# A change to a kernel

A Trainium2 kernel in raw Bass. Each change is traced through the code before it is run; then its result is given, and at the end why.

## The inputs

From the reference program:

~~~python
kernel_name = 'mk_conv_seq_d4_conv_nchw64_r4_4caf64'
~~~

The reference program's inputs, by name, type and shape:

~~~text
x: float32 [8, 16, 64, 64]
L0_conv_gn_w: float32 [16]
L0_conv_gn_b: float32 [16]
L0_conv_gate_w: float32 [16, 16]
L0_conv_gate_b: float32 [16]
L0_conv_upd_w: float32 [16, 16]
L0_conv_upd_b: float32 [16]
L1_conv_w1: float32 [96, 16]
L1_conv_g1: float32 [96]
L1_conv_b1: float32 [96]
L1_conv_m1: float32 [96]
L1_conv_v1: float32 [96]
L1_conv_wd: float32 [96, 1, 3, 3]
L1_conv_g2: float32 [96]
L1_conv_b2: float32 [96]
L1_conv_m2: float32 [96]
L1_conv_v2: float32 [96]
L1_conv_we: float32 [8, 16, 96]
L1_conv_g3: float32 [16]
L1_conv_b3: float32 [16]
L1_conv_m3: float32 [16]
L1_conv_v3: float32 [16]
L1_conv_wr: float32 [8, 16]
L1_conv_br: float32 [8]
L2_conv_w1: float32 [16, 16, 3, 3]
L2_conv_b1: float32 [16]
L2_conv_ow1: float32 [18, 16, 3, 3]
L2_conv_ob1: float32 [18]
L2_conv_g1: float32 [16]
L2_conv_be1: float32 [16]
L2_conv_w2: float32 [16, 16, 3, 3]
L2_conv_b2: float32 [16]
L2_conv_ow2: float32 [18, 16, 3, 3]
L2_conv_ob2: float32 [18]
L2_conv_g2: float32 [16]
L2_conv_be2: float32 [16]
L3_conv_centers1: float32 [16, 144]
L3_conv_gamma1: float32 [16]
L3_conv_beta1: float32 [16]
L3_conv_centers2: float32 [16, 144]
L3_conv_gamma2: float32 [16]
L3_conv_beta2: float32 [16]
~~~

## The kernel

This version passes the check below. Parts that the changes do not touch are left out, as marked.

~~~python
from contextlib import ExitStack
import numpy as np
import concourse.bass as bass
from concourse import mybir
F32 = mybir.dt.float32
I32 = mybir.dt.int32
BF16 = mybir.dt.bfloat16
ALU = mybir.AluOpType
ACT = mybir.ActivationFunctionType
AX = mybir.AxisListType
P = 128
B, C, H, W = 8, 16, 64, 64
N = H * W
CH = 512
NCH = N // CH
PIECE = N // 4
CR = CH // W
HID, NT = 96, B * 96 // P
Q = 32
NG3 = HID // Q
NGRP = B * NG3
E = 8
K = 9
PW = W + 2
PADN = PW * PW
XW = W + 4
XN = XW * XW
BLK = 16
BR = H // BLK
BPX = BR * W
QW = 16
NBK = 6
X0 = [0, 11, 22, 33, 44, 54]
WB = [11, 11, 10]
NU = len(WB)
HALO = 3
XQ = W + 2 * HALO
SLOTS = 4
NB = H // SLOTS
KR = K * SLOTS
ER = KR + 3
TW = 22
SX = W // 2
NM = NB // 2
GR = 2 * SLOTS
MROWS = GR + 2
KP = 16
ZROWS = 12
NCHUNK = NB // 2
CHUNKS = [(8 * c + 1 if c else 0, min(8 * c + 9, H)) for c in range(NCHUNK)]
CHUNK_ROWS = 9
XLIM, YLIM, XMID = 1.5, 1.0, 0.5
EPS = 1e-5
D2_EPS = 1e-12
REACH = 67
SPAN = REACH + 1
NG = 5
VEC = {}
# ... lines 59 to 65 left out
NVEC = sum(w for _, w in VEC.values())
WREP = {}
# ... lines 68 to 71 left out
NWREP = sum(w for _, w in WREP.values())
TENSOR_HALVES = ((0, 0), (1, 0), (1, 1), (2, 0), (3, 0), (4, 0), (4, 1), (5, 0), (5, 1))
VECTOR_HALVES = ((0, 1), (2, 1), (3, 1))
BLOCKS = (((1, 0), (1, 1)), ((2, 0), (2, 1)), ((3, 0), (3, 1)), ((4, 0), (4, 1)), ((5, 0), (5, 1)), (), (), (), ())
ROUTE_STEP, MIX_STEP = 7, 8
FIRST_TAP, SECOND_TAP = 3, 6
CONST = {}
# ... lines 79 to 81 left out
    CONST[name] = (sum(w for _, w in CONST.values()), width)
NCONST = sum(w for _, w in CONST.values())
# ... lines 84 to 86 left out
    def put(name, value):
        o, w = CONST[name]
        c[:, o:o + w] = value
# ... lines 90 to 112 left out
def build(nc, x, const, entries, vectors, weights, offset_weights, hidden_weights, out):
    with ExitStack() as ctx:
        SIZE = 53200
        arena = ctx.enter_context(nc.sbuf_tensor("arena", [P, SIZE], F32))
        taken = [0]
        def place(width, at=None):
            if at is None:
                at = taken[0]
                taken[0] += width
            assert at + width <= SIZE, (at, width)
            return at
        def ap(at, dims, p0=0, pn=P):
            return bass.AP(arena, at + p0 * SIZE, [[SIZE, pn]] + [list(d) for d in dims])
        def cols(at, n, p0=0, pn=P):
            return ap(at, [[1, n]], p0, pn)
        CON = place(NCONST)
        VE = place(NVEC)
        WR = place(NWREP)
        def con(name, i=0, n=None):
            o, w = CONST[name]
            return cols(CON + o + i, w if n is None else n)
        def vec(name, i=0, n=1, pn=P):
            o, _ = VEC[name]
            return cols(VE + o + i, n, 0, pn)
        SMALL = place(720)
        small_at = [SMALL]
        def small(n):
            small_at[0] += n
            assert small_at[0] <= SMALL + 720
            return small_at[0] - n
        MATS = place(2 * P + NT * P + NGRP * Q + NT * K * Q)
        W_GATE, W_UPD, W_HID = MATS, MATS + P, MATS + 2 * P
        W_OUT = W_HID + NT * P
        W_WIDE = place(4 * Q)
        W_DIAG = W_OUT + NGRP * Q
        W_MIX = MATS + 2 * K * Q
        W_GATE_X, W_UPD_X = W_DIAG, W_DIAG + P
        W_CONV = [MATS, W_DIAG]
        W_S64 = [W_OUT, W_DIAG + 2 * K * Q]
        assert 2 * K * Q <= (2 + NT) * P and K * 64 <= NGRP * Q and 2 * K * Q + K * 64 <= NT * K * Q
        BIG = taken[0]
        T_HID = [place(N) for _ in range(NT)]
        T_PAD = [place(PADN) for _ in range(4)]
        XIN = place(N)
        INS = ER * W
        GS = ER * TW
        RING = 3
        IN = BIG
        INK = 2 * KR * W
        IN_AT = (IN, IN + 2 * INS, IN + 2 * INS + INK)
        assert (NB - 1) % 3 == 0
        G = IN_AT[2] + INK
        YA = G + RING * 3 * GS
        XA = YA + N
        assert T_PAD[0] <= XA and XA + XN <= T_PAD[3]
        SAMP = XA + XN
        SPAR = 2 * GR * K * SX
        SR = GR * K * SX
        SE = SAMP + 2 * SPAR
        ZB = SE + 2 * 3 * SX
        ZROW = NBK * 64
        ZC = ZB + ZROWS * ZROW
        ZCB = CHUNK_ROWS * C
        ZCS = NBK * ZCB
        place(0, ZC + 2 * ZCS)
        XT = SAMP
        RAW = YA
        D1 = SAMP + SPAR
        NATS = 4 * CH
        assert 8 * CH <= SPAR and 2 * NATS <= min(N, SPAR)
        PROJ = T_PAD[3] + PADN - 2 * CH
        xt_d = nc.dram_tensor("columns", [2, XQ, 4, H, C], F32, kind="Internal").ap()
        off_d = nc.dram_tensor("offsets", [2, B * KP, H, W], F32, kind="Internal").ap()
        batch_d = nc.dram_tensor("offsets_by_batch", [B, NB, 2 * INS], F32, kind="Internal").ap()
        flag_d = nc.dram_tensor("reach", [P, 8], F32, kind="Internal").ap()
        psum = ctx.enter_context(nc.psum_tensor("psum", [P, 8, CH], F32))
        def ps(bank, off, n, pn=P):
            return psum[0:pn, bank, off:off + n]
        def ps_q(quadrant, bank):
            return psum[quadrant * Q:(quadrant + 1) * Q, bank, 0:CH]
        def ps_t(half, bank, off, n):
            return psum[half * 64:(half + 1) * 64, bank, off:off + n]
        def ap_ps(bank, dims, off=0):
            return bass.AP(psum, bank * CH + off, [[8 * CH, P]] + [list(d) for d in dims])
        def sem(name):
            return ctx.enter_context(nc.semaphore(name))
# ... lines 199 to 230 left out
        s_tp = sem("columns_turned")
        s_xta, s_xtv = sem("columns_copied_by_scalar"), sem("columns_copied_by_vector")
        s_xs = [sem("first_columns_stored"), sem("other_columns_stored")]
        s_zc = [sem("even_windows_loaded"), sem("odd_windows_loaded")]
        s_zv, s_za = sem("window_rows_spread_by_vector"), sem("window_rows_spread_by_scalar")
        s_cv, s_cve = sem("offset_products_ready"), sem("offsets_written")
        s_d1 = sem("offsets_bounded")
        s_ds = [sem(f"bounded_offsets_stored_{m}") for m in range(4)]
        s_in = [[sem(f"{axis}_offsets_loaded_{i}_of_three") for axis in "xy"] for i in range(3)]
        s_ar = [sem(f"offsets_arranged_{i}_of_four") for i in range(4)]
        s_u, s_nd, s_g = sem("offset_distances_ready"), sem("y_terms_ready"), sem("tent_products_ready")
        s_un, s_se = sem("samples_ready"), sem("samples_copied")
        s_ct, s_yc, s_yd = sem("rows_contracted"), sem("rows_copied"), sem("shared_rows_added")
        s_am, s_fd, s_fb = sem("reach_ready"), sem("reach_stored"), sem("reach_loaded")
        s_red = sem("chunk_reach_ready")
        s_rw, s_ro, s_rs, s_rp = (sem("far_weights_ready"), sem("far_offsets_spread"), sem("far_samples_ready"),
                                  sem("far_products_ready"))
        s_any, s_fc = sem("farthest_known"), sem("far_chain")
        s_nrm = sem("normed_relu_ready")
        s_dw3, s_cz = sem("distance_weights_ready"), sem("second_padding_cleared")
        s_sq, s_box = sem("squares_ready"), sem("box_sums_ready")
        s_dp, s_d2, s_dist = sem("distance_products_ready"), sem("squared_distances_ready"), sem("distances_ready")
        s_hp, s_ha, s_hv = sem("border_rows_moved"), sem("borders_by_scalar"), sem("borders_by_vector")
        s_x3, s_x3v = sem("second_input_by_scalar"), sem("second_input_by_vector")
        s_fin, s_res = sem("final_sums_ready"), sem("results_ready")
        block = ctx.enter_context(nc.Block())
        def conv_bank(m):
            return 4 if m % 2 == 0 else 0
        HALF = N // 2
        HALF_ROWS = H // 2 + 2
        def dw_bank(step):
            return 0 if (len(TENSOR_HALVES) - 1 - step) % 2 == 0 else 4
        def blocks_before(step):
            return 2 + sum(len(blocks) for blocks in BLOCKS[:step])
        XR = T_HID[4]
        WIDE = [(t, pair, half) for t, half in VECTOR_HALVES for pair in range(4)
                if any(n // (2 * NG3) == pair for n in range(4 * t, 4 * t + 4))]
        assert len(WIDE) <= 4
        def spread_pair(pair, half):
            return XR + (2 * pair + half) * CH
        STAT, MV, GV, NC_ = small(6 * NCH), small(4), small(4), small(4)
        ROUT = small(max(B, C))
        XSP = small(NCH)
        W_XS = small(B)
        BN = small(3 * NT)
        B2Q = small(2 * NG3)
        GB, GBN, UB = small(1), small(1), small(1)
        NBV = 2 * NT + 1 + NG3
        BV = small(NBV)
        BT2 = small(NT)
        S3, B3 = small(1), small(1)
        WDS = small(NT * K)
        XS = small(1)
        FM = small(4 * 4 * 8)
        FMAX = small(8)
        OB = small(2)
        OBQ = small(4)
        COUNT = small(1)
        ENTRY = small(6)
        LAST = small(1)
        C2 = small(2)
        T0, T1, T2, T3, T4, T5 = T_HID
        FSEL, FW = IN_AT[2], IN_AT[2] + P
        FO = FW + P
        FN = FO + 2 * BPX
        FTY, FTX, FROW, FACC = (FN + (2 + i) * BPX for i in range(4))
        FSUM = G
        FCONV = FSUM + 2 * K
        assert FACC + BPX <= G and FCONV + 2 * K * P <= YA
        FALL = IN_AT[1]
        FKEY = FALL + P * 8
        FHIT = FKEY + K * BLK
        FATTR = FHIT + K * BLK
        FREACH = FATTR + 6 * K * BLK
        FNUMBER = FREACH + 2 * K * BLK
        FTAP = FNUMBER + K * BLK
        assert FNUMBER + 5 * K * BLK <= IN_AT[2]
        REGION = 2 * CR
        RP = REGION + 2
        PAIRN = RP * PW
# ... lines 311 to 316 left out
        W_DT = [place(K * P, MATS), place(K * P, SAMP)]
        JUNK = [MATS + K * P, SAMP + K * P]
        assert (K + 2) * P <= (2 + NT) * P + NGRP * Q
        SPLIT = PW // 2 + 1
        def xa_rows(ch):
            return ap(XA + (ch * CR + 2) * XW + 2, [[XW, CR], [1, W]])
        def pad_rows(buf, row, col):
            return ap(buf + row * PW + col, [[PW, CR], [1, W]])
        def loaded(eng, at, low, high):
            return eng.value_load(cols(at, 1, 0, 1).bitcast(I32), min_val=low, max_val=high)
        def in_rows(n):
            return ER if n in (0, NB - 1) else KR
        def in_at(n, axis):
            return IN_AT[n % 3] + axis * in_rows(n) * W
        def in_count(L, n):
            return 64 * ((NB + 2 - n % 3) // 3 * L + n // 3 + 1)
        def arranged(L, n):
            return 32 * ((14 if n % 4 in (0, 3) else 12) * L + 3 * (n // 4 + 1) + (2 if n % 4 == 0 or n == NB - 1 else 0))
        def g_at(unit, d):
            return G + (unit % RING * 3 + d) * GS
        def z_at(row, blk):
            return ZB + (row - 1) % ZROWS * ZROW + blk * 64
        def fresh_rows(n):
            return (0 if n == 0 else SLOTS * n + 1), min(SLOTS * n + SLOTS + 1, H)
        def window_rows(n):
            first, end = fresh_rows(n)
            c = next(c for c, (a, b) in enumerate(CHUNKS) if a <= first < b)
            return c, ((0, 1), (1, end)) if n == 0 else ((first, end),)
        def spread_views(c, a, b, i):
            return (ap(z_at(a, 0) + i * C, [[64, NBK], [ZROW, b - a], [1, C]]),
                    ap(ZC + c % 2 * ZCS + (a - CHUNKS[c][0]) * C, [[ZCB, NBK], [C, b - a], [1, C]]))
        def spread_part(eng, c, a, b, i):
            return eng.tensor_scalar(*spread_views(c, a, b, i), con("image4", i, 1), None, ALU.mult)
        def turned_rows(g_, r, step):
            return (ap(XT + (4 * g_ + r) * C, [[step * C, 2], [H // 2 * C, B], [1, C]]),
                    ap_ps(g_, [[step * P, 2], [C, B], [1, C]], r * P))
        def row_parts(bank, s, rho, y, rows):
            return ((ap(YA + y * W + WB[0] * s, [[W, rows], [TW, 2], [1, WB[0]]]),
                     ap_ps(bank, [[SX, rows], [WB[0], 2], [1, WB[0]]], rho * SX)),
                    (ap(YA + y * W + 2 * TW + WB[2] * s, [[W, rows], [1, WB[2]]]),
                     ap_ps(bank, [[SX, rows], [1, WB[2]]], rho * SX + 2 * WB[0])))
        UNITS = NB * NU
        @block.sync
        def _(sp):
            for i in range(4):
                sp.dma_start(cols(XIN + i * PIECE, PIECE),
                             x.rearrange("b c h w -> (b c) (h w)")[:, i * PIECE:(i + 1) * PIECE]
                             ).then_inc(s_x[i], 16)
            sp.dma_start(cols(CON, NCONST), const).then_inc(s_const, 16)
            sp.dma_start(cols(VE, NVEC), vectors).then_inc(s_vec, 16)
            sp.dma_start(cols(WR, NWREP), weights).then_inc(s_wrep, 16)
            sp.dma_start(cols(W_HID, NT * P), hidden_weights).then_inc(s_hw, 16)
            sp.wait_ge(s_padz, 1)
            for first in (0, W + HALO):
                for r in range(2):
                    sp.dma_start(bass.AP(xt_d.tensor, (r * XQ + first) * 4 * H * C, [[H * C, 4 * HALO], [1, H * C]]),
                                 cols(T_PAD[3], H * C, 0, 4 * HALO)).then_inc(s_zp, 16)
            for pair in (0, 2):
                for ch in range(NCH):
                    sp.wait_ge(s_xsum, ch + 1)
                    sp.dma_start(cols(spread_pair(pair, ch // 4), CH, Q * (ch % 4), Q),
                                 cols(XIN + ch * CH, CH, Q * pair, Q)
                                 ).then_inc(s_xr0[ch // 4] if pair == 0 else s_xr2, 16)
            def store_offsets(L, m):
                sp.wait_ge(s_d1, 4 * L + m + 1)
                for axis in range(2):
                    for h in range(2):
                        sp.dma_start(bass.AP(off_d.tensor, axis * B * KP * N + (2 * m + h) * CH,
                                             [[N, 2 * KP], [2 * KP * N, 4], [1, CH]]),
                                     ap(D1 + m % 2 * NATS, [[CH, 4], [1, CH]], 64 * axis + Q * h, Q)
                                     ).then_inc(s_ds[m], 16)
            def arrange_batch(L, n):
# ... lines 389 to 391 left out
                elif L == 1:
                    sp.wait_ge(s_u, NB)
                def taps(ky, at, step, row, rows):
                    for axis in range(2):
                        sp.dma_start(bass.AP(batch_d.tensor, (2 * n * ER + axis * in_rows(n)) * W + at,
                                             [[2 * NB * INS, B], [step, 3], [1, rows * W]]),
                                     bass.AP(off_d.tensor, (axis * B * KP + 3 * (ky + 1)) * N + row * W,
                                             [[KP * N, B], [N, 3], [1, rows * W]])).then_inc(s_ar[n % 4], 16)
                for ky in (-1, 0, 1):
                    row = SLOTS * n - ky
# ... lines 402 to 445 left out
        def _(dve):
            v = nc.vector
            count = [0]
            def link(ins):
                count[0] += 1
                ins.then_inc(s_v, 1)
                dve.wait_ge(s_v, count[0])
            def chunk_stats(src, ch):
                return v.bn_stats(cols(STAT + 6 * ch, 6), cols(src + ch * CH, CH))
            def channel_stats(shift=None):
                link(v.bn_aggr(cols(MV, 2), cols(STAT, 6 * NCH)))
                if shift is not None:
                    link(v.tensor_tensor(cols(MV, 1), cols(MV, 1), shift, ALU.add))
                v.scalar_tensor_tensor(cols(MV + 1, 1), cols(MV, 1), cols(MV, 1), cols(MV + 1, 1), ALU.mult,
                                       ALU.add).then_inc(s_stat, 1)
# ... lines 461 to 494 left out
            def by_image(at, name, width):
                o, _ = CONST["same_image"]
                return v.tensor_tensor(ap(at, [[width, B], [1, width]]),
                                       ap(WR + WREP[name][0], [[0, B], [1, width]]),
                                       ap(CON + o, [[C, B], [0, width]]), ALU.mult)
# ... lines 500 to 547 left out
            def clip_hidden(t, half):
                first, end = (0, HALF_ROWS) if half == 0 else (HALF_ROWS, PW)
                dve.wait_ge(s_relu, NCH * t + (5 if half == 0 else NCH))
                part = cols(T_PAD[t % 4] + first * PW, (end - first) * PW)
                v.tensor_scalar(part, part, 6.0, None, ALU.min).then_inc(s_clip, 1)
            def clip_depthwise(step):
                t, half = TENSOR_HALVES[step]
                dve.wait_ge(s_dwa, 4 * step + 4)
                part = cols(T_HID[t] + half * HALF, HALF)
                v.tensor_scalar(part, part, 6.0, None, ALU.min).then_inc(s_hid, 1)
# ... lines 558 to 570 left out
            def pool_channels():
                dve.wait_ge(s_xsum, NCH)
                link(v.tensor_reduce(cols(XS, 1), cols(XSP, NCH), AX.X, ALU.add))
                v.tensor_scalar(cols(W_XS, B), ap(CON + CONST["same_image"][0], [[C, B]]), cols(XS, 1), None,
                                ALU.mult).then_inc(s_pool_w, 1)
            def spread_routing():
                dve.wait_ge(s_rsig, 1)
                v.tensor_tensor(ap(W_MIX, [[C, B], [1, C]]), ap(CON + CONST["same_channel"][0], [[0, B], [1, C]]),
                                ap(ROUT, [[1, B], [0, C]]), ALU.mult).then_inc(s_mixw, 1)
# ... lines 580 to 623 left out
            def copy_columns(L, g_):
                dve.wait_ge(s_tp, 8 * L + g_ + 1)
                v.tensor_copy(*turned_rows(g_, 0, 3))
                v.tensor_scalar(*turned_rows(g_, 1, 1), -1.0, None, ALU.mult).then_inc(s_xtv, 1)
            def bound_offsets(L, m):
                dve.wait_ge(s_cve, 16 * L + 4 * m + 4)
                if m >= 2:
                    dve.wait_ge(s_ds[m - 2], 64 * (L + 1))
                raw, d1 = RAW + m % 2 * NATS, D1 + m % 2 * NATS
                link(v.tensor_scalar(cols(d1, NATS), cols(raw, NATS), con("minus_limit"), con("limit"), ALU.max,
                                     ALU.min))
                v.tensor_tensor(ap(d1, [[W, 4 * 8], [1, W]], 0, 64), ap(d1, [[W, 4 * 8], [1, W]], 0, 64),
                                ap(CON + CONST["ramp"][0], [[0, 4 * 8], [1, W]], 0, 64), ALU.add).then_inc(s_d1, 1)
            def reach(L, m):
                ins = v.tensor_reduce(cols(FM + m * 32, 32), ap(RAW + m % 2 * NATS, [[W, 32], [1, W]]), AX.X, ALU.max,
                                      apply_absolute_value=True)
                ins.then_inc(s_red, 1)
                if m == 3:
                    dve.wait_ge(s_red, 4 * (L + 1))
                    v.tensor_reduce(cols(FMAX, 8), ap(FM, [[1, 8], [8, 16]]), AX.X, ALU.max).then_inc(s_am, 1)
            def batch(L, n):
# ... lines 645 to 648 left out
                for u in range(NU):
                    unit = NU * n + u
                    part = lambda at: ap(at + u * TW, [[W, rows], [1, 2 * WB[u]]])
                    term = lambda d: ap(g_at(unit, d), [[TW, rows], [1, 2 * WB[u]]])
                    dve.wait_ge(s_nd, UNITS * L + unit + 1)
                    for odd in range(2):
                        own = ap(g_at(unit, 1) + odd * TW, [[2 * TW, KR // 2], [1, 2 * WB[u]]])
                        v.scalar_tensor_tensor(own, own, 1.0, ap(tx + odd * W + u * TW, [[2 * W, KR // 2], [1, 2 * WB[u]]]),
                                               ALU.subtract, ALU.mult, reverse0=(odd == 1))
                    v.scalar_tensor_tensor(term(0), part(ty), 0.0, part(tx), ALU.max, ALU.mult)
                    v.scalar_tensor_tensor(term(2), part(ty), 0.0, part(tx), ALU.min, ALU.mult).then_inc(s_g, 1)
            def spread_windows(L, n):
                c, parts = window_rows(n)
                dve.wait_ge(s_zc[c % 2], 64 * (NCHUNK // 2 * L + c // 2 + 1))
                dve.wait_ge(s_un, UNITS * L + NU * max(n - 1, 0))
                for a, b in parts:
                    for i in range(2):
                        ins = spread_part(v, c, a, b, i)
                ins.then_inc(s_zv, 1)
            def add_shared_rows(L, j):
                dve.wait_ge(s_yc, NM * L + j + 1)
                for s in range(2):
                    for own, new in row_parts(4 + 2 * (j % 2) + s, s, 0, GR * j - 1, 2):
                        ins = v.tensor_tensor(own, own, new, ALU.add)
                ins.then_inc(s_yd, 1)
            def far_link(ins, last=False):
                ins.then_inc(s_fc, 1)
                if last:
                    dve.wait_ge(s_fc, dve.snap(far_chain) + 1)
                dve.reg_add(far_chain, far_chain, 1)
                if not last:
                    dve.wait_ge(s_fc, dve.snap(far_chain))
            far_chain = dve.alloc_register("far_chain")
            far_done = dve.alloc_register("far_done_by_vector")
            dve.reg_mov(far_chain, 0)
            dve.reg_mov(far_done, 0)
            def far_block(L):
                every = lambda at, n: ap(at, [[K * BLK, n], [1, K * BLK]], 0, 1)
                far_link(v.tensor_reduce(cols(LAST, 1, 0, 1), every(FKEY, 1), AX.X, ALU.max))
                far_link(v.tensor_scalar(every(FHIT, 1), every(FKEY, 1), cols(LAST, 1, 0, 1), None, ALU.is_equal))
# ... lines 689 to 711 left out
                v.tensor_tensor(ap(FW, [[C, B], [1, C]]),
                                ap(WR + WREP[f"cw{L}"][0] + kx * C + ky * (3 * C), [[0, B], [1, C]]),
                                ap(CON + CONST["same_image"][0], [[C, B], [0, C]]), ALU.mult).then_inc(s_rw, 1)
                dve.reg_add(far_done, far_done, 1)
                dve.wait_ge(s_ro, dve.snap(far_done))
# ... lines 717 to 721 left out
                for off, at, plane, size in ((FO, step_at(blk + ky + (SPAN - 1)), rows, H),
# ... lines 723 to 727 left out
                    far_link(v.tensor_scalar(cols(off, BPX), cols(off, BPX), at, None, ALU.subtract))
                def tent_before_relu(dst, off, i):
                    far_link(v.tensor_scalar(cols(dst, BPX), cols(off, BPX), -1.0, step_at(i + 1), ALU.mult, ALU.add))
                    far_link(v.scalar_tensor_tensor(cols(dst, BPX), cols(off, BPX), step_at(i - 1), cols(dst, BPX),
                                                    ALU.subtract, ALU.min))
# ... lines 733 to 758 left out
            def far_taps(L):
                dve.wait_ge(s_fb, 32 * (L + 1))
                flat = lambda at: cols(at, K * BLK, 0, 1)
                both = cols(FREACH, 2 * K * BLK, 0, 1)
                for i, axis in enumerate((1, 0)):
                    for h in range(2):
                        ins = v.tensor_reduce(ap(FREACH + i * K * BLK + h * 8, [[BLK, K], [1, 8]], 0, 1),
                                              ap(FALL + (axis * 4 + h * 2) * 128, [[8, K], [1, 8], [128, 2]], 0, 1),
                                              AX.X, ALU.max)
                link(ins)
                link(v.tensor_scalar(flat(FREACH + K * BLK), flat(FREACH + K * BLK), XMID, None, ALU.subtract))
                link(v.tensor_scalar(cols(FATTR, 2 * K * BLK, 0, 1), both, REACH - 2.0, None, ALU.min))
                link(v.scalar_tensor_tensor(both, both, 1.0, cols(FATTR, 2 * K * BLK, 0, 1), ALU.is_gt, ALU.mult))
                link(v.tensor_scalar(both, both, 1.0, None, ALU.add))
                link(v.tensor_tensor(flat(FHIT), flat(FREACH), flat(FREACH + K * BLK), ALU.max))
                link(v.tensor_scalar(flat(FHIT), flat(FHIT), 1.0, None, ALU.is_gt))
                link(v.tensor_reduce(cols(LAST, 1, 0, 1), flat(FHIT), AX.X, ALU.add))
                v.tensor_scalar(flat(FREACH + K * BLK), flat(FREACH + K * BLK), 1.0, None, ALU.add)
                v.tensor_tensor(flat(FKEY), flat(FHIT), flat(FNUMBER), ALU.mult)
                v.tensor_copy(cols(COUNT, 1, 0, 1).bitcast(I32), cols(LAST, 1, 0, 1)).then_inc(s_any, 1)
                dve.wait_ge(s_any, L + 1)
                return loaded(dve, COUNT, 0, K * BLK)
            def far_samples(L, many):
                with dve.If(many > 0):
                    with dve.Fori(0, many):
                        far_block(L)
            def distance_weights(L):
                o = WR + WREP[f"dt{L}"][0]
                link(v.tensor_scalar(cols(o, K * C), cols(o, K * C), -2.0, None, ALU.mult))
                v.tensor_tensor(ap(W_DT[L], [[P, K], [C, B], [1, C]]), ap(o, [[C, K], [0, B], [1, C]]),
                                ap(CON + CONST["same_image"][0], [[0, K], [C, B], [0, C]]),
                                ALU.mult).then_inc(s_dw3, 1)
                link(v.tensor_tensor_reduce(cols(JUNK[L], K * C), cols(WR + WREP[f"cn{L}"][0], K * C),
                                            cols(WR + WREP[f"cn{L}"][0], K * C), 1.0, 0.0, ALU.mult, ALU.add,
                                            cols(C2 + L, 1)))
            def layer2(L):
# ... lines 795 to 798 left out
                    copy_columns(L, g_)
                reach(L, 0)
                for m in (1, 2):
                    bound_offsets(L, m)
                    reach(L, m)
                for n in range(NB):
                    if n < 2:
                        spread_windows(L, n)
                    batch(L, n)
                    if n == 0:
                        bound_offsets(L, 3)
                        reach(L, 3)
                    j = n // 2 - 2
                    if n % 2 == 0 and j >= 1:
                        add_shared_rows(L, j)
                many = far_taps(L)
                dve.wait_ge(s_yd, (NM - 1) * L + NM - 3)
                for ch in range(NM - 3):
                    chunk_stats(YA, ch)
                for j in (NM - 2, NM - 1):
                    add_shared_rows(L, j)
                    dve.wait_ge(s_yd, (NM - 1) * L + j)
                    chunk_stats(YA, j - 1)
                dve.wait_ge(s_yc, NM * (L + 1))
                link(chunk_stats(YA, NM - 1))
                far_samples(L, many)
                channel_stats(vec(f"db{L}"))
                norm_coefficients(1 + L, C, vec(f"dg{L}"), vec(f"dbe{L}"), vec(f"db{L}"))
                for ch in range(NCH):
                    dve.wait_ge(s_nrm, NCH * L + ch + 1)
                    v.tensor_tensor(xa_rows(ch), xa_rows(ch), ap(YA + ch * CH, [[W, CR], [1, W]]),
                                    ALU.add).then_inc(s_xa, 1)
            for L in range(2):
                layer2(L)
            def box(L, rows, pitch, src, dst):
                sq = lambda dx: ap(src + dx, [[pitch, rows], [1, W]])
                hs = ap(dst, [[W, rows], [1, W]])
                link(v.tensor_tensor(hs, sq(0), sq(1), ALU.add))
                return v.tensor_tensor(hs, hs, sq(2), ALU.add)
            def boxes_of_images():
                for part, (first, end) in enumerate(((0, SPLIT), (SPLIT, PW))):
                    dve.wait_ge(s_sq, part + 1)
                    box(0, end - first, XW, SQ3 + (first + 1) * XW + 1, HS3 + first * W).then_inc(s_box, 1)
            def boxes_of_pairs():
                for i in range(4):
                    dve.wait_ge(s_sq, 2 + i + 1)
                    box(1, REGION, PW, SQ3 + i * PAIRN + PW, HS3 + (i * RP + 1) * W).then_inc(s_box, 1)
                dve.wait_ge(s_sq, 7)
                sq = lambda dx: ap(SQ3 + dx, [[PAIRN, 4], [(RP - 1) * PW, 2], [1, W]])
                hs = ap(HS3, [[RP * W, 4], [(RP - 1) * W, 2], [1, W]])
                link(v.tensor_tensor(hs, sq(0), sq(1), ALU.add))
                v.tensor_tensor(hs, hs, sq(2), ALU.add).then_inc(s_box, 1)
# ... lines 851 to 866 left out
            def second_input():
                dve.wait_ge(s_cz, 1)
                dve.wait_ge(s_coef, 4)
                part = lambda i: ap(XP3 + i * PAIRN + PW + 1, [[PW, REGION], [1, W]])
                for i in (2, 3):
                    ins = v.tensor_scalar(part(i), ap(D3 + 2 * i * CH, [[W, REGION], [1, W]]), cols(NC_, 1),
                                          cols(NC_ + 1, 1), ALU.mult, ALU.add)
                link(ins)
                for i in (2, 3):
                    v.tensor_scalar(part(i), part(i), 0.0, None, ALU.max).then_inc(s_x3v, 1)
            def copy_lower_borders():
                dve.wait_ge(s_hp, 2)
                for j in range(3):
                    ins = v.tensor_copy(ap(XP3 + (RP - 1) * PW + 1, [[PAIRN, 4], [1, W]], Q * j, Q),
                                        psum[Q * j:Q * (j + 1), 4 + j + 1, 4 * W:8 * W].rearrange(
                                            "p (i w) -> p i w", w=W))
                ins.then_inc(s_hv, 1)
# ... lines 884 to 894 left out
        def _(act):
            a = nc.scalar
            def deviation(n):
                act.wait_ge(s_var, n + 1)
                a.activation(cols(GV + 3, 1), cols(GV + 2, 1), ACT.Sqrt).then_inc(s_std, 1)
# ... lines 900 to 924 left out
            act.wait_ge(s_padz, 1)
            def hidden(t, half, bank):
                if t == 3:
                    act.wait_ge(s_zp, 64)
                if t >= 4:
                    act.wait_ge(s_dw, 4 + 4 * max(step for step, part in enumerate(TENSOR_HALVES) if part[0] == t - 4))
                    act.wait_ge(s_dvd, sum(part[0] <= t - 4 for part in VECTOR_HALVES))
                for i in range(4):
                    ch = 4 * half + i
                    act.wait_ge(s_c1, NCH * t + ch + 1)
                    a.activation(pad_rows(T_PAD[t % 4], ch * CR + 1, 1), ap_ps(bank + i, [[W, CR], [1, W]]),
                                 ACT.Relu, bias=cols(BN + NT + t, 1), scale=cols(BN + t, 1)).then_inc(s_relu, 1)
            def depthwise_relu(step):
                t, half = TENSOR_HALVES[step]
                for i in range(4):
                    act.wait_ge(s_dw, 4 * step + i + 1)
                    a.activation(cols(T_HID[t] + half * HALF + i * CH, CH), ps(dw_bank(step) + i, 0, CH), ACT.Relu,
                                 bias=cols(B2Q + (4 * t + i) % NG3, 1)).then_inc(s_dwa, 1)
# ... lines 943 to 966 left out
            def copy_columns(L, g_):
                act.wait_ge(s_tp, 8 * L + g_ + 1)
                a.activation(*turned_rows(g_, 0, 3), ACT.Copy)
                a.activation(*turned_rows(g_, 1, 1), ACT.Copy, scale=-1.0).then_inc(s_xta, 1)
            def copy_offsets(L, m):
                if m >= 2:
                    act.wait_ge(s_red, 4 * L + m - 1)
                    act.wait_ge(s_d1, 4 * L + m - 1)
                for i in range(4):
                    act.wait_ge(s_cv, 16 * L + 4 * m + i + 1)
                    a.activation(cols(RAW + m % 2 * NATS + i * CH, CH), ps(conv_bank(m) + i, 0, CH), ACT.Identity,
                                 bias=cols(OB + L, 1)).then_inc(s_cve, 1)
            def spread_windows(L, n):
                c, parts = window_rows(n)
                act.wait_ge(s_zc[c % 2], 64 * (NCHUNK // 2 * L + c // 2 + 1))
                act.wait_ge(s_un, UNITS * L + NU * max(n - 1, 0))
                for a, b in parts:
                    for i in range(2 if n < 2 else 0, 4):
                        ins = nc.scalar.activation(*spread_views(c, a, b, i), ACT.Copy, scale=con("image4", i, 1))
                ins.then_inc(s_za, 1)
            def distances(L, n):
                act.wait_ge(s_in[n % 3][0], in_count(L, n))
                tx = cols(in_at(n, 0), in_rows(n) * W)
                a.activation(tx, tx, ACT.Abs, bias=con("minus_q")).then_inc(s_u, 1)
            def y_terms(L, unit):
                n, u = divmod(unit, NU)
                if u == 0:
                    act.wait_ge(s_in[n % 3][1], in_count(L, n))
                if unit >= RING:
                    act.wait_ge(s_un, UNITS * L + unit - RING + 1)
                a.activation(ap(g_at(unit, 1), [[TW, KR], [1, 2 * WB[u]]]),
                             ap(in_at(n, 1) + u * TW, [[W, KR], [1, 2 * WB[u]]]), ACT.Abs).then_inc(s_nd, 1)
            def copy_samples(L, unit):
                n, u = divmod(unit, NU)
                w, bank = WB[u], unit % 2 * 2
                act.wait_ge(s_un, UNITS * L + unit + 1)
                if n // 2 >= 2:
                    act.wait_ge(s_ct, NM * L + n // 2 - 1)
                edge = n in (0, NB - 1)
                to = SAMP + n // 2 % 2 * SPAR + n % 2 * SLOTS * K * SX + u * WB[0]
                for half, sign in ((0, 1.0), (1, -1.0)):
                    ins = a.activation(ap(to + half * 2 * K * SX, [[SR, 2], [SX, 2 * K], [1, w]]),
                                       ap_ps(bank, [[CH, 2], [w, 2 * K], [1, w]], half * 2 * K * w), ACT.Copy, scale=sign)
                if edge:
                    ins = a.activation(ap(SE + u * WB[0], [[3 * SX, 2], [SX, 3], [1, w]]),
                                       ap_ps(bank, [[CH, 2], [w, 3], [1, w]], KR * w), ACT.Copy,
                                       scale=-1.0 if n == 0 else 1.0)
                ins.then_inc(s_se, 1)
            def copy_rows(L, j):
                rho = 1 if j == 0 else 2
                y = GR * j - 1 + rho
                act.wait_ge(s_ct, NM * L + j + 1)
                for s in range(2):
                    for own, new in row_parts(4 + 2 * (j % 2) + s, s, rho, y, min(GR * j + GR + 1, H) - y):
                        ins = a.activation(own, new, ACT.Copy)
                ins.then_inc(s_yc, 1)
            act.wait_ge(s_ob, 1)
            for L in range(2):
                act.wait_ge(s_xa, NCH * (L + 1))
                copy_offsets(L, 0)
                for g_ in (0, 2, 4, 6):
                    copy_columns(L, g_)
# ... lines 1029 to 1059 left out
            for L in range(2):
                if L == 0:
                    for first, end in ((0, SPLIT + 1), (SPLIT + 1, XW)):
                        act.wait_ge(s_xa, 2 * NCH + (5 if first == 0 else NCH))
                        a.activation(cols(SQ3 + first * XW, (end - first) * XW), cols(XA + first * XW, (end - first) * XW),
                                     ACT.Square).then_inc(s_sq, 1)
# ... lines 1066 to 1102 left out
        def _(pe):
            t_ = nc.tensor
            def group_sums(n, mask):
                pe.wait_ge(s_stat, n + 1)
                t_.matmul(ps(0, 0, 2), con(mask), cols(MV, 2), start=True, stop=True).then_inc(s_grp, 1)
            pe.wait_ge(s_const, 16)
            group_sums(0, "same_pair")
            pe.wait_ge(s_w0, 2)
            pe.wait_ge(s_coef, 1)
            t_.matmul(ps(7, 0, 1), cols(W_GATE, P), cols(NC_ + 1, 1), start=True, stop=True)
            t_.matmul(ps(7, 1, 1), cols(W_UPD, P), cols(NC_ + 1, 1), start=True, stop=True).then_inc(s_lb, 1)
            pe.wait_ge(s_w0, 4)
            for ch in range(NCH):
                if ch >= 4:
                    pe.wait_ge(s_g_act, ch - 3)
                t_.matmul(ps(ch % 4, 0, CH), cols(W_GATE_X, P), cols(XIN + ch * CH, CH), start=True,
                          stop=True).then_inc(s_gate, 1)
                if ch == 3:
                    pe.wait_ge(s_gb, 1)
                if ch >= 4:
                    pe.wait_ge(s_blend, ch - 3)
                t_.matmul(ps(4 + ch % 4, 0, CH), cols(W_UPD_X, P), cols(XIN + ch * CH, CH), start=True,
                          stop=True).then_inc(s_upd, 1)
            pe.wait_ge(s_blend, NCH)
            pe.wait_ge(s_hw, 16)
            pe.wait_ge(s_g_act, NCH)
            def first_hidden():
                for ch in range(NCH):
                    pe.wait_ge(s_xsum, ch + 1)
                    t_.matmul(ps(dw_bank(ch // 4) + ch % 4, 0, CH), cols(W_HID, P), cols(XIN + ch * CH, CH), start=True,
                              stop=True).then_inc(s_c1, 1)
            def hidden(t, half, bank):
                pe.wait_ge(s_relu, 4 * (2 * t + half))
                if t < 3:
# ... lines 1137 to 1141 left out
                for i in range(4):
# ... lines 1143 to 1146 left out
                    ins.then_inc(s_c1, 1)
            def route(bank):
                pe.wait_ge(s_pool_w, 1)
                t_.matmul(ps(bank, 0, B), cols(WR + WREP["wr"][0], P), cols(W_XS, B), start=True,
                          stop=True).then_inc(s_route, 1)
            def mix_experts(bank):
                pe.wait_ge(s_mixw, 1)
                for g_ in range(NG3):
                    ins = t_.matmul(ps(bank, g_ * P, P), cols(WR + WREP["we"][0] + g_ * P, P), cols(W_MIX, P),
                                    start=True, stop=True)
                ins.then_inc(s_mix, 1)
# ... lines 1158 to 1219 left out
            for L in range(2):
# ... lines 1221 to 1233 left out
                def turn_columns(g_):
                    for r in range(4 * g_, 4 * g_ + 4):
                        for half in range(2):
                            ins = t_.matmul(ps_t(half, g_, r % 4 * P, P), cols(XA + (half * H // 2 + r + 2) * XW + 2, W),
                                            con("ident"), start=True, stop=True)
                    ins.then_inc(s_tp, 1)
                def sample(unit):
# ... lines 1241 to 1249 left out
                    for p in rows_:
# ... lines 1251 to 1253 left out
                        for s in range(2):
                            for r in range(2):
                                window = cols(z_at(p, 2 * u + s), 64, 64 * r, 64)
                                ins = t_.matmul(ps_t(s, bank + r, first * K * w, many * K * w), window,
                                                ap(g_at(unit, d0) + first * TW + s * w,
                                                   [[GS + TW, many], [SLOTS * TW, K], [1, w]], 64 * r, 64),
                                                start=(p == rows_[0]), stop=(p == rows_[-1]), skip_group_check=True)
                                if (n, p) in ((0, 0), (NB - 1, H - 1)):
                                    ins = t_.matmul(ps_t(s, bank + r, KR * w, 3 * w), window,
                                                    ap(g_at(unit, 0 if n == 0 else 2) + KR * TW + s * w,
                                                       [[TW, 3], [1, w]], 64 * r, 64),
                                                    start=False, stop=(p == rows_[-1]), skip_group_check=True)
                    ins.then_inc(s_un, 1)
                def contract(j, first=0, end=K):
                    if first == 0:
                        pe.wait_ge(s_se, UNITS * L + 2 * NU * (j + 1))
                        if j >= 2:
                            pe.wait_ge(s_yc, NM * L + j - 1)
                        if j >= 3:
                            pe.wait_ge(s_yd, (NM - 1) * L + j - 2)
                    for k in range(first, end):
                        for r in range(2):
                            for s in range(2):
                                bank = 4 + 2 * (j % 2) + s
                                weights_ = cols(W_S64[L] + k * 64, 64, 64 * s, 64)
                                ins = t_.matmul(ps_t(r, bank, (2 - k // 3) * SX, GR * SX), weights_,
                                                ap(SAMP + j % 2 * SPAR + r * SR + k * SX, [[K * SX, GR], [1, SX]],
                                                   64 * s, 64),
                                                start=(k == 0), stop=(k == K - 1), skip_group_check=True)
                                if (j, k // 3) in ((0, 0), (NM - 1, 2)):
                                    ins = t_.matmul(ps_t(r, bank, (1 if j == 0 else GR) * SX, SX), weights_,
                                                    cols(SE + (r * 3 + k % 3) * SX, SX, 64 * s, 64),
                                                    start=False, stop=(k == K - 1), skip_group_check=True)
                    if end == K:
                        ins.then_inc(s_ct, 1)
                pe.wait_ge(s_wc, 16 * (L + 1))
                convolve(0)
# ... lines 1291 to 1312 left out
                def far_block():
# ... lines 1314 to 1326 left out
                    pe.wait_ge(s_rs, pe.snap(far_done))
                    t_.matmul(ps(1, 0, BPX), cols(FW, P), cols(FACC, BPX), start=True, stop=True).then_inc(s_rp, 1)
                pe.wait_ge(s_any, L + 1)
                many = loaded(pe, COUNT, 0, K * BLK)
# ... lines 1331 to 1334 left out
            def move_borders():
                pe.wait_ge(s_x3, 2)
                pe.wait_ge(s_x3v, 2)
                for row, step, at in ((REGION, 1, 0), (1, -1, 4 * W)):
                    for j in range(4):
                        if 0 <= j + step < 4:
                            ins = t_.matmul(psum[Q * (j + step):Q * (j + step + 1), 4 + j, at:at + 4 * W],
                                            cols(CON + CONST["ident"][0] + Q * j, Q, Q * j, Q),
                                            ap(XP3 + row * PW + 1, [[PAIRN, 4], [1, W]], Q * j, Q),
                                            start=True, stop=True)
                    ins.then_inc(s_hp, 1)
            def distances(L):
                def image(row, i, j):
                    if L == 0:
                        return ap(XA + (REGION * j + row + 1) * XW + 1, [[XW, CR], [1, W]], Q * i, Q)
                    return ap(XP3 + j * PAIRN + row * PW, [[PW, CR], [1, W]], Q * i, Q)
                def sums(row, i, j):
                    return cols(HS3 + ((REGION * j if L == 0 else RP * j) + row) * W, CH, Q * i, Q)
                def taps(c, first, end):
                    for step in range(first, end):
                        k = (step + 3) % K
                        if L == 1 and step == 6 and c == 0:
                            pe.wait_ge(s_ha, 1)
                            pe.wait_ge(s_hv, 1)
                        for i in range(4):
                            for j in range(4):
                                at = image(CR * c + k // 3, i, j)
                                at = bass.AP(at.tensor, at.offset + k % 3, at.ap)
                                t_.matmul(ps_q(j, 4 * c + i), cols(W_DT[L] + k * P + Q * i, Q, Q * i, Q), at,
                                          start=(step == 0), stop=False)
                def norms(c):
                    if c == 0:
                        pe.wait_ge(s_box, 2 if L == 0 else 7)
                    for ky in range(3):
                        for i in range(4):
                            for j in range(4):
                                ins = t_.matmul(ps_q(j, 4 * c + i),
                                                cols(CON + CONST["same_image"][0] + Q * i, Q, Q * i, Q),
                                                sums(CR * c + ky, i, j), start=False, stop=(ky == 2))
                            if ky == 2:
                                ins.then_inc(s_dp, 1)
# ... lines 1376 to 1392 left out
        def _(pool):
# ... lines 1394 to 1404 left out
            def fill_wide_weights():
                pool.wait_ge(s_wo, 1)
                pool.wait_ge(s_woz, 1)
                for part, n in [(part, n) for part, (t, pair, _) in enumerate(WIDE) for n in range(4 * t, 4 * t + 4)
                                if n // (2 * NG3) == pair]:
                    ins = g.tensor_copy(cols(W_WIDE + part * Q, Q, Q * (n % 4), Q), cols(W_OUT + n * Q, Q, Q * (n % 4), Q))
                ins.then_inc(s_wide, 1)
            def store_columns(L, part):
                first, end = ((0, 20), (20, 32))[part]
                groups = (3, 2) if part == 0 else (4, 4)
                pool.wait_ge(s_xta, 4 * L + groups[0])
                pool.wait_ge(s_xtv, 4 * L + groups[1])
                for half in range(2):
                    for r in range(2):
                        g.dma_start(bass.AP(xt_d.tensor, ((r * XQ + HALO) * 4 * H + half * H // 2 + first) * C,
                                             [[4 * H * C, W], [H * C, 4], [1, (end - first) * C]]),
                                     ap(XT + r * 4 * H // 2 * C + first * C, [[H // 2 * C, 4], [1, (end - first) * C]],
                                        64 * half, 64)).then_inc(s_xs[part], 16)
# ... lines 1423 to 1435 left out
            def load_batch(L, n):
                pool.wait_ge(s_ar[n % 4], arranged(L, n))
                if n >= 3:
                    pool.wait_ge(s_g, UNITS * L + NU * (n - 2))
                for axis in range(2):
                    for half in range(2):
                        for r in range(2):
                            g.dma_start(cols(in_at(n, axis), in_rows(n) * W, 64 * r + 32 * half, 32),
                                        bass.AP(batch_d.tensor, 2 * (4 * r * NB + n) * INS + axis * in_rows(n) * W,
                                                [[0, QW // 2], [2 * NB * INS, 4], [1, in_rows(n) * W]])
                                        ).then_inc(s_in[n % 3][axis], 16)
            for pair in (1, 3):
                for ch in range(NCH):
                    pool.wait_ge(s_xsum, ch + 1)
                    g.dma_start(cols(spread_pair(pair, ch // 4), CH, Q * (ch % 4), Q),
                                cols(XIN + ch * CH, CH, Q * pair, Q)
                                ).then_inc(s_xr1[ch // 4] if pair == 1 else s_xr3, 16)
            fill_wide_weights()
            pool.wait_ge(s_zp, 64)
# ... lines 1455 to 1469 left out
def layout(i):
# ... lines 1471 to 1474 left out
    def vec(name, value):
        o, w = VEC[name]
        vectors[:, o:o + w] = value.reshape(P, w)
    def wrep(name, value):
        o, w = WREP[name]
        weights[:, o:o + w] = value.reshape(P, w)
    per_channel = lambda a: np.tile(f(a), B)
# ... lines 1482 to 1488 left out
    by_tile = lambda a: np.tile(f(a), (B,) + (1,) * (f(a).ndim - 1)).reshape(NT, P, -1).transpose(1, 0, 2)
# ... lines 1490 to 1492 left out
    for name in ("g2", "b2", "m2", "v2"):
        vec(name + "q", np.tile(f(i["L1_conv_" + name]).reshape(NG3, Q).T, (P // Q, 1)))
# ... lines 1495 to 1500 left out
    per_image = lambda a: np.tile(f(a), (B, 1))
# ... lines 1502 to 1504 left out
    wrep("we", np.tile(f(i["L1_conv_we"]).reshape(E * C, NG3, 1, Q), (1, 1, P // Q, 1)))
# ... lines 1506 to 1521 left out
    for t in range(NT):
        for j in range(4):
            image, group = divmod(4 * t + j, NG3)
            rows = np.arange(P) // C == image if t == 0 else np.arange(P) // C % 2 == image % 2
            hidden_weights[rows, t, j] = np.tile(w1[Q * group:Q * (group + 1)].T, (rows.sum() // C, 1))
    return vectors, weights, offset_weights, hidden_weights.reshape(P, NT * P)
def kernel(**inputs):
# ... lines 1529 to 1535 left out
    args = [nc.dram_tensor(k, a.shape, F32, kind="ExternalInput").ap() for k, a in arrays.items()]
    args.append(nc.dram_tensor("out_0", (B, C, H, W), F32, kind="ExternalOutput").ap())
# ... lines 1538 to 1541 left out
~~~

## The check

Each version is built for the chip and then run in the instruction-level simulator with its race detector on. The run must end, and the outputs must be finite and agree with the reference within bounds. A version can fail by a data race, a semaphore race, a deadlock, NaN or inf, wrong values, a read of memory that it has not written, or a refusal by the build. The simulator fills memory that was never written with NaN and refuses most reads of bytes that still belong to an earlier tile.

## Change 1, to the kernel above

~~~diff
--- before.py
+++ after.py
@@ -240,7 +240,7 @@
         s_ar = [sem(f"offsets_arranged_{i}_of_four") for i in range(4)]
         s_u, s_nd, s_g = sem("offset_distances_ready"), sem("y_terms_ready"), sem("tent_products_ready")
         s_un, s_se = sem("samples_ready"), sem("samples_copied")
-        s_ct, s_yc, s_yd = sem("rows_contracted"), sem("rows_copied"), sem("shared_rows_added")
+        s_ct, s_yc = sem("rows_contracted"), sem("rows_copied")
         s_am, s_fd, s_fb = sem("reach_ready"), sem("reach_stored"), sem("reach_loaded")
         s_red = sem("chunk_reach_ready")
         s_rw, s_ro, s_rs, s_rp = (sem("far_weights_ready"), sem("far_offsets_spread"), sem("far_samples_ready"),
@@ -665,12 +665,6 @@
                     for i in range(2):
                         ins = spread_part(v, c, a, b, i)
                 ins.then_inc(s_zv, 1)
-            def add_shared_rows(L, j):
-                dve.wait_ge(s_yc, NM * L + j + 1)
-                for s in range(2):
-                    for own, new in row_parts(4 + 2 * (j % 2) + s, s, 0, GR * j - 1, 2):
-                        ins = v.tensor_tensor(own, own, new, ALU.add)
-                ins.then_inc(s_yd, 1)
             def far_link(ins, last=False):
                 ins.then_inc(s_fc, 1)
                 if last:
@@ -808,18 +802,12 @@
                     if n == 0:
                         bound_offsets(L, 3)
                         reach(L, 3)
-                    j = n // 2 - 2
-                    if n % 2 == 0 and j >= 1:
-                        add_shared_rows(L, j)
                 many = far_taps(L)
-                dve.wait_ge(s_yd, (NM - 1) * L + NM - 3)
-                for ch in range(NM - 3):
+                dve.wait_ge(s_yc, NM * L + NM - 1)
+                for ch in range(NM - 2):
                     chunk_stats(YA, ch)
-                for j in (NM - 2, NM - 1):
-                    add_shared_rows(L, j)
-                    dve.wait_ge(s_yd, (NM - 1) * L + j)
-                    chunk_stats(YA, j - 1)
                 dve.wait_ge(s_yc, NM * (L + 1))
+                chunk_stats(YA, NM - 2)
                 link(chunk_stats(YA, NM - 1))
                 far_samples(L, many)
                 channel_stats(vec(f"db{L}"))
@@ -1013,7 +1001,7 @@
                                        scale=-1.0 if n == 0 else 1.0)
                 ins.then_inc(s_se, 1)
             def copy_rows(L, j):
-                rho = 1 if j == 0 else 2
+                rho = 1 if j == 0 else 0
                 y = GR * j - 1 + rho
                 act.wait_ge(s_ct, NM * L + j + 1)
                 for s in range(2):
@@ -1269,9 +1257,12 @@
                         pe.wait_ge(s_se, UNITS * L + 2 * NU * (j + 1))
                         if j >= 2:
                             pe.wait_ge(s_yc, NM * L + j - 1)
-                        if j >= 3:
-                            pe.wait_ge(s_yd, (NM - 1) * L + j - 2)
                     for k in range(first, end):
+                        if k == K - 1 and j >= 1:
+                            pe.wait_ge(s_yc, NM * L + j)
+                            for s in range(2):
+                                for old, new in row_parts(4 + 2 * (j % 2) + s, s, 0, GR * j - 1, 2):
+                                    t_.matmul(new, con("ident"), old, start=False, stop=False, skip_group_check=True)
                         for r in range(2):
                             for s in range(2):
                                 bank = 4 + 2 * (j % 2) + s
~~~

### Trace

1. The diff, hunk by hunk.
- Hunk 1 drops the semaphore `s_yd`.
- Hunk 2 deletes the VectorE `add_shared_rows`, which added rows 0 and 1 of PSUM banks `4 + 2*(j%2) + s` into `YA` rows `8j-1, 8j`.
- Hunk 3 removes its calls. `chunk_stats(YA, ch)` for ch 0..5 now follows `s_yc >= NM*L + NM - 1`, and chunks 6 and 7 follow `s_yc >= NM*(L+1)`.
- Hunk 4 makes `copy_rows` start at bank row 0 for j >= 1.
- Hunk 5 drops TensorE's `s_yd` wait. Before tap k = 8 it waits on `s_yc >= NM*L + j` and issues matmuls with `con("ident")`, moving operand `old` (YA) and output `new` (PSUM).

2. Constants. NB = 16, NM = 8, GR = 8, SX = 32, TW = 22, WB = [11, 11, 10]. A bank holds 10 rows of 32 columns, which is columns 0..319. Tap k writes rows `2 - k//3` to `9 - k//3`. Bank row rho is image row `8j - 1 + rho`.

3. Names. Is `s_yd` still used? The printed uses are `add_shared_rows`, two waits in `layer2` and the wait in `contract`, and all of them are removed. In `contract` the new loop binds `s`, and the `for s in range(2)` below rebinds it. `ins` is left untouched, so `s_ct` still rides on the last original matmul.

4. `copy_rows` coverage.
- j = 0: y = 0, rows 0..8.
- j = 1: y = 7, `min(17, 64) - 7` = 10 rows, 7..16, from bank rows 0..9.
- j = 4: rows 31..40.
- j = 7: y = 55, `min(65, 64) - 55` = 9 rows, 55..63.

The PSUM views end at column 319, inside one bank. Rows `8j-1, 8j` are rewritten by block j, so bank rows 0 and 1 must already hold block j-1's part.

5. Are those rows of YA written before TensorE reads them? For j = 1, `old` is rows 7 and 8, written by `copy_rows(L, 0)`, which increments `s_yc` to 8L+1. The new wait is `s_yc >= 8L+1`. For j = 4 it reads rows 31 and 32 after 8L+4. For j = 7 it reads rows 55 and 56 after 8L+7, which is `copy_rows(L, 6)` covering rows 47..56. The increment sits on the last of four activations. The Trainium skill, "PSUM — Partial Sum Buffer", gives the ScalarE queue as strict FIFO, and the two `s` values together cover all 64 columns.

6. Can ScalarE overwrite rows `8j-1, 8j` while TensorE reads them? `copy_rows(j)` waits on `s_ct >= 8L+j+1`, carried by a matmul issued after the new ones. That PSUM page states that matmuls start and complete in program order. The write by `copy_rows(j)` after the one by `copy_rows(j-1)` is chained through `s_yc`, then the PE wait, then `s_ct`.

7. Bank reuse without `s_yd`. Banks for j are 4,5 (even) or 6,7 (odd). Their only remaining reader is `copy_rows(j-2)`, covered by `s_yc >= 8L+j-1`, which stays. While block j accumulates, ScalarE reads the other pair of banks.

8. Written-bits. Per (r, bank), k = 0 has `start=True`, clears the bits of that half's quadrants and writes rows 2..9. k = 3 writes rows 1..8, overwriting row 1 where the bit is clear. k = 6 writes rows 0..7. So before k = 8, rows 0 and 1 have their bits set on all 128 partitions, for r = 0 and r = 1. The new `start=False` matmuls add, and k = 8 adds on top. With an identity stationary operand the sum equals the old VectorE add.

9. The operand shapes of the new matmul. `con("ident")` is 128 partitions by its table width `w`, and that width is the number of output partitions. The constant table is left out. The one printed use of the whole constant is in `turn_columns`: `matmul(ps_t(half, g_, r % 4 * P, P), cols(XA + ..., W), con("ident"))`. There the stationary operand is 128×64, the output is 64 partitions by P = 128 columns, and `con("ident")` is the moving operand. That makes its width 128. `move_borders` reads columns up to `Q*3 + Q` = 128, which agrees. So the stationary operand is 128×128 and the output has 128 partitions, matching `ap_ps`'s `[8*CH, P]`.

10. Free dims.
- First part: `old` is `[[64,2],[22,2],[1,11]]` and `new` is `[[32,2],[11,2],[1,11]]`, 44 elements each.
- Second part: `[[64,2],[1,10]]` against `[[32,2],[1,10]]`, 20 elements each.

All are fp32, SBUF in and PSUM out, inside one bank, with dim 0 stepping one row. The element orders pair up index for index. Moving operands with three free dims already occur in `sample`. A strided, multi-dim PSUM output is new among the printed matmuls. The PSUM page treats non-contiguous matmul outputs as slow and says a strided output sets bits only on the columns it addresses, so the hardware allows it. The builder's handling of it is not printed.

11. Row tiles. The existing matmuls use operand partitions `64*s` and write bank `4 + 2*(j%2) + s`, so each bank sees one row tile. The new matmul uses all 128 rows and writes both banks, next to 64-row neighbours. The PSUM page warns that writes from different row tiles of one tiling mode into one bank collide. Here a full-array matmul shares its rows with either neighbour's tile, so it is not a second row tile of the 64-row mode. The Trainium skill does not say more on mixing modes, and a residual risk stays.

12. Can the stronger PE wait hang? TensorE now needs `copy_rows(j-1)` inside `contract(j)`, where it needed `copy_rows(j-2)` before. `copy_rows(j-1)` waits only on `s_ct >= 8L+j`, which TensorE has already raised. A cycle needs ScalarE to hold, ahead of that copy, a wait on TensorE work issued after the new wait in `contract(j)`. The ScalarE and TensorE schedules are left out. From printed lines: `contract(j)` starts after `s_se` for batch 2j+1. For j = 2 to 6 the old Vector code waited on `copy_rows(j-1)` right after `batch(2j+2)`, ahead of `batch(2j+3)`, so that copy cannot sit behind samples of batch 2j+3. `contract(j)` must finish before `copy_samples` of batch 2j+4. The window left for a cycle is narrow, and no printed line shows one.

13. VectorE statistics. Chunk ch is rows 8ch..8ch+7, and row 8ch+7 is final after `copy_rows(ch+1)`.
- Chunks 0..5 need copy 6, count 8L+7, which is the wait.
- Chunks 6 and 7 need copy 7, count 8L+8, also waited.
- Copy 7 writes rows 55..63, while chunk 5 ends at row 47.

The `bn_stats` outputs are disjoint `STAT` slices, with the `link` on the last one before `bn_aggr`. The earlier readers of `RAW = YA` (`reach`, `bound_offsets`) precede `batch(1)`, whose `s_g` increments still come after them.

14. Weighing. The values, the written-bits, the YA hand-offs and the bank reuse all close on printed lines. The open risks are possible rather than certain: a hang from step 12, the builder's view of the strided output, and the mixed-tile bank write. The riskiest new access is TensorE's read of YA rows `8j-1, 8j`. It is closed before by `pe.wait_ge(s_yc, NM * L + j)` and after by `act.wait_ge(s_ct, NM * L + j + 1)`. The version is expected to pass.

Verdict before the run: it passes the check (chance of passing: 62 in 100).

### Result

The version passed the check. It also gave the right result on a Trainium2 chip.

## Why change 1 passed

A near version failed with a data race:

~~~text
PsumBankConflict: PSUM bank conflict (core 0): PE WRITE(psum) and the earlier PE WRITE(psum) both use PSUM bank 7, partitions 0-31, and nothing orders them: the earlier instruction is PE instruction #2745 and engine PE is only synchronized with PE instructions through #2707. PSUM collision: two Tensor Engine matmuls from different row tiles (stationary operands at SBUF partitions 64 and 0, tiling mode 64x64) write the same PSUM bank quadrant (partitions 0-63 and 0-63) without ordering. The PE array runs different row tiles of one tiling mode concurrently; on trn2 this is NRT error 1004 (PSUM_COLLISION) at 4 or more fp32 columns per matmul and silently wrong sums at 1-2 columns.
[cut]
~~~

From that version to this one:

~~~diff
--- before.py
+++ after.py
@@ -351,10 +351,9 @@
             return (ap(XT + (4 * g_ + r) * C, [[step * C, 2], [H // 2 * C, B], [1, C]]),
                     ap_ps(g_, [[step * P, 2], [C, B], [1, C]], r * P))
-        def row_parts(bank, s, rho, y, rows, p0=0, pn=P):
-            of_bank = lambda dims, off: bass.AP(psum, p0 * 8 * CH + bank * CH + off, [[8 * CH, pn]] + dims)
-            return ((ap(YA + y * W + WB[0] * s, [[W, rows], [TW, 2], [1, WB[0]]], p0, pn),
-                     of_bank([[SX, rows], [WB[0], 2], [1, WB[0]]], rho * SX)),
-                    (ap(YA + y * W + 2 * TW + WB[2] * s, [[W, rows], [1, WB[2]]], p0, pn),
-                     of_bank([[SX, rows], [1, WB[2]]], rho * SX + 2 * WB[0])))
+        def row_parts(bank, s, rho, y, rows):
+            return ((ap(YA + y * W + WB[0] * s, [[W, rows], [TW, 2], [1, WB[0]]]),
+                     ap_ps(bank, [[SX, rows], [WB[0], 2], [1, WB[0]]], rho * SX)),
+                    (ap(YA + y * W + 2 * TW + WB[2] * s, [[W, rows], [1, WB[2]]]),
+                     ap_ps(bank, [[SX, rows], [1, WB[2]]], rho * SX + 2 * WB[0])))
         UNITS = NB * NU
         @block.sync
@@ -1262,9 +1261,7 @@
                         if k == K - 1 and j >= 1:
                             pe.wait_ge(s_yc, NM * L + j)
-                            for r in range(2):
-                                for s in range(2):
-                                    for old, new in row_parts(4 + 2 * (j % 2) + s, s, 0, GR * j - 1, 2, 64 * r, 64):
-                                        t_.matmul(new, cols(CON + CONST["ident"][0] + 64 * r, 64, 64 * r, 64), old,
-                                                  start=False, stop=False, skip_group_check=True)
+                            for s in range(2):
+                                for old, new in row_parts(4 + 2 * (j % 2) + s, s, 0, GR * j - 1, 2):
+                                    t_.matmul(new, con("ident"), old, start=False, stop=False, skip_group_check=True)
                         for r in range(2):
                             for s in range(2):
~~~

The change could most easily have broken where the carried rows are added into a bank that the tap matmuls also write. In `contract`, `weights_ = cols(W_S64[L] + k * 64, 64, 64 * s, 64)` and `bank = 4 + 2 * (j % 2) + s` share the index `s`, so each bank is written from one 64-row tile only.

The near version added the rows with `cols(CON + CONST["ident"][0] + 64 * r, 64, 64 * r, 64)` for both `r` into every bank. Bank 7 (odd j, s = 1) gets its taps from partition 64, and for r = 0 an identity matmul from partition 0 into partitions 0-63. That pair matches the message's bank, stationary partitions and output partitions, and the `s_yc` wait does not order it.

The rule comes from the message and agrees with the Trainium skill, "PSUM — Partial Sum Buffer": different row tiles of one tiling mode must not write one bank quadrant unordered. The line that keeps this version right is `t_.matmul(new, con("ident"), old, start=False, stop=False, skip_group_check=True)`. Its stationary operand spans all 128 partitions, so it is not a second 64x64 row tile. The chip run gave the right result; no chip run of the near version is shown.

The trace in hindsight. Step 14 named the read of YA as the riskiest new access, while the near version failed at the bank write of step 11. Step 11 decided it: each bank sees one row tile, and the full-array identity matmul is not another tile of the 64-row mode. The near version's conflict confirms that this was the real risk. Steps 5, 6 and 8 closed the YA hand-off and the accumulation. Step 9 inferred the width 128 of `con("ident")` from `turn_columns`, because the constant table is left out. Step 12 rested on left-out ScalarE and TensorE schedules. The result settles the three open doubts for this run: it did not hang, the build took the strided PSUM output, and the mixed-size writes raised no conflict.

To carry over. When a matmul is added into a PSUM bank that tiled matmuls already write, list the start partition and row count of the stationary operand for every writer of that bank quadrant. Two different row tiles of one tiling mode that write one bank quadrant need a wait or an explicit drain between them, or separate banks or quadrants.
